# A change to a kernel

A Trainium2 kernel in raw Bass. Each change is traced through the code before it is run; then its result is given, and at the end why.

## The inputs

From the reference program:

~~~python
kernel_name = 'mk_prb_d2_jaxref_r4_bc7f5e'
~~~

The reference program's inputs, by name, type and shape:

~~~text
L0_attn_x: float32 [16, 512, 256]
L0_attn_Wq: float32 [256, 1024]
L0_attn_Wk: float32 [256, 256]
L0_attn_Wv: float32 [256, 256]
L0_attn_Wo: float32 [1024, 256]
L0_attn_polarity_direction: float32 [16]
L0_attn_gtp_gamma: float32 [16]
L0_ffn_g1: float32 [256]
L0_ffn_w_qkv: float32 [256, 768]
L0_ffn_w_o: float32 [256, 256]
L0_ffn_g2: float32 [256]
L0_ffn_w_router: float32 [256, 8]
L0_ffn_w1: float32 [8, 256, 512]
L0_ffn_w2: float32 [8, 512, 256]
L1_attn_w_qkv: float32 [768, 256]
L1_attn_w_out: float32 [256, 256]
L1_attn_b_out: float32 [256]
L1_ffn_W_r: float32 [256, 256]
L1_ffn_W_k: float32 [256, 256]
L1_ffn_W_v: float32 [256, 256]
L1_ffn_mu_r: float32 [256]
L1_ffn_mu_k: float32 [256]
~~~

## The kernel

This version passes the check below. Parts that the changes do not touch are left out, as marked.

~~~python
from contextlib import ExitStack
import concourse.bass as bass
from concourse import mybir
F32 = mybir.dt.float32
BF16 = mybir.dt.bfloat16
F16 = mybir.dt.float16
I32 = mybir.dt.int32
U32 = mybir.dt.uint32
ALU = mybir.AluOpType
ACT = mybir.ActivationFunctionType
AX = mybir.AxisListType
P = 128
B, T, D = 16, 512, 256
NT = T // P
NC = D // P
HS, DS = 16, 16
# ... lines 17 to 30 left out
QUERY = "hhhmml"
KEY = "hmlhmh"
# ... lines 33 to 37 left out
class Attention:
    def __init__(self, sem, name, heads):
        self.H = heads
# ... lines 41 to 52 left out
        self.out_copied = sem(name + "_out_copied")
# ... lines 54 to 58 left out
def pe_attention(pe, nc, A, R, scores, value, between):
    U, H, rows = A.units, A.H, A.rows
    lag = LOOK + 2
    for n in range(U + lag + H):
# ... lines 63 to 66 left out
        if 0 <= q < U // H:
            g, qt, _ = A.at(q * H)
            if share == 0:
                pe.wait_ge(A.copied_v, (q + 1) * H // 2)
                pe.wait_ge(A.copied_a, (q + 1) * H // 2)
                if qt == 0:
                    wait(pe, A.out_copied, g)
            nt = A.tiles(q * H)
            part = -(-nt // H)
            for j in range(share * part, min(nt, (share + 1) * part)):
                for i in range(H):
                    m = pe.matmul(R.OT[rows * i:rows * (i + 1), qt * P:(qt + 1) * P], value(g, i, j),
# ... lines 79 to 100 left out
def copy_unit(eng, copy, A, R, u, done):
# ... lines 102 to 105 left out
    copy(R.pts[:, q % 2, u % A.H, 0:n, :], R.PT[u % 2][:, 0:n * P].rearrange("p (j q) -> p j q", j=n)).then_inc(done, 1)
def dve_attention(dve, nc, A, R, bias_of, between):
    U, H = A.units, A.H
    per = NT * H
    for n in range(U + LATE + 2 + H):
# ... lines 111 to 124 left out
        if v >= per - 1 and (v + 1) % per == 0 and v < U:
            g = v // per
            dve.wait_ge(A.pv_ready, NT * (g + 1))
            nc.vector.tensor_copy(R.outT[:, g, :], R.OT[:, :]).then_inc(A.out_copied, 1)
            dve.wait_ge(A.out_copied, g + 1)
            dve.wait_ge(A.spread_ready, g + 1)
            nc.vector.tensor_tensor(R.outT[:, g, :], R.outT[:, g, :], R.SPREAD[:, :], ALU.mult).then_inc(A.out_ready, 1)
        if n < U:
            between(n)
def act_attention(act, nc, A, R, between):
    U = A.units
    for n in range(U + LATE):
# ... lines 137 to 143 left out
        if u >= 0 and u % 2 == 1:
            copy_unit(act, nc.scalar.copy, A, R, u, A.copied_a)
        if n < U:
            between(n)
class SmallSetup:
    QUERY = "hhhmml"
    KEY = "hmlhmh"
# ... lines 151 to 176 left out
    def high(self, act, a):
        for e in range(2):
            act.wait_ge(self.s.rot_ready, 2 * a + e + 1)
            self.nc.scalar.copy(self.R.parts[2 * a + e][:, 0, :], self.work[a][e]).then_inc(self.s.high_done, 1)
# ... lines 181 to 184 left out
    def mid(self, act, a):
        for e in range(2):
            act.wait_ge(self.s.rest_ready, 2 * a + e + 1)
            self.nc.scalar.copy(self.R.parts[2 * a + e][:, 1, :], self.work[a][2 + e]).then_inc(self.s.mid_done, 1)
# ... lines 189 to 193 left out
    def values(self, act):
        R, s = self.R, self.s
        for h in range(2):
            act.wait_ge(s.v_ready, 2 * h + 2)
            self.nc.scalar.copy(R.vpad[:, 2 * h:2 * h + 2, :, 0:DS], R.bank[4 + h][:, :].rearrange("p (t h d) -> p t h d", t=2, h=HS)).then_inc(s.v_done, 1)
    def stack(self, sp):
        R, s = self.R, self.s
        for a in range(2):
            for n, part in enumerate("hml"):
                for e in range(2):
                    sp.wait_ge((s.high_done, s.mid_done, s.low_done)[n], 2 * a + e + 1)
                    for slot, wanted in enumerate((self.QUERY, self.KEY)[a]):
                        if wanted == part:
                            row = DS * slot + DS // 2 * e
                            sp.dma_start((R.qs, R.ks)[a][row:row + DS // 2, :, :], R.parts[2 * a + e][:, n, :]).then_inc(s.stacked, 16)
# ... lines 209 to 227 left out
class SmallAttention:
    H = 4
    def __init__(self, sem, name, causal):
# ... lines 231 to 242 left out
        self.out_copied = sem(name + "_out_copied")
# ... lines 244 to 258 left out
def pe_small_attention(pe, nc, A, R, at_end=None, bank_free=None):
    H = A.H
    for n in range(A.units + SPREAD_LAG + 3):
# ... lines 262 to 293 left out
        if 0 <= q < A.quads:
            g, qt, _ = A.at(q * H)
            if share == 0:
                pe.wait_ge(A.exp_ready, (q + 1) * H)
                if qt == 0:
                    wait(pe, A.out_copied, g)
            nt = A.tiles(q * H)
            part = -(-nt // H)
            for j in range(share * part, min(nt, (share + 1) * part)):
                for i in range(H):
                    m = pe.matmul(R.OT[32 * i:32 * (i + 1), qt * P:(qt + 1) * P], R.vpad[:, j, g * H + i, :],
# ... lines 305 to 310 left out
        if g is not None:
            pe.wait_ge(A.out_copied, g + 1)
            wait(pe, A.out_ready, g)
            for t in range(NT):
                m = pe.matmul(R.SPREAD[:, t * H:(t + 1) * H], R.outT[:, g, t * P:(t + 1) * P], R.ident[:, DS:P:32], start=True, stop=True)
# ... lines 316 to 329 left out
def dve_small_attention(dve, nc, A, R, between=None):
    for n in range(A.units + SPREAD_LAG + 4):
# ... lines 332 to 341 left out
        if g is not None:
            dve.wait_ge(A.spread_ready, g + 1)
            nc.vector.tensor_tensor(R.outT[:, g, :], R.outT[:, g, :], R.SPREAD[:, :], ALU.mult).then_inc(A.out_ready, 1)
        if between and n < A.units:
            between(n)
def act_small_attention(act, nc, A, R):
    for n in range(A.units + SPREAD_LAG + 1):
        g = A.group_at(n, SPREAD_LAG)
        if g is not None:
            act.wait_ge(A.pv_ready, NT * (g + 1))
            nc.scalar.copy(R.outT[:, g, :], R.OT[:, :]).then_inc(A.out_copied, 1)
        q = A.quad_at(n, MAX_LAG)
        if q is not None:
            act.wait_ge(A.max_turned, q + 1)
            g, qt, _ = A.at(q * A.H)
            nc.scalar.copy(R.qs[96:128, g * A.H:(g + 1) * A.H, qt * P:(qt + 1) * P],
                           R.MAXT[96:128, 0:P * A.H // 2].bitcast(BF16).rearrange("p (h q) -> p h q", h=A.H)).then_inc(A.max_placed, 1)
        u = n - TURN_LAG
        if 0 <= u < A.units:
# ... lines 361 to 363 left out
            nc.scalar.activation(R.pts[:, q % 2, u % A.H, 0:w, :], R.bank[S_BANKS + u % T_BANKS][:, 0:w * P].rearrange("p (j q) -> p j q", j=w),
                                 ACT.Exp, scale=DS ** -0.5).then_inc(A.exp_ready, 1)
# ... lines 366 to 381 left out
def room_for_attention(R, sb, ps):
    R.bank = [ps(f"bank{i}", [P, 512], F32) for i in range(8)]
    R.S, R.PT, R.OT, R.SPREAD = R.bank[0:BANKS], R.bank[4:6], R.bank[6], R.bank[7]
# ... lines 385 to 397 left out
    R.w_o = sb("w_o", [P, 4, D], F32)
def load_padded_output_weights(sp, R, w, sem):
    v = w.rearrange("(g i d) n -> i d g n", g=4, i=4)
    for i in range(4):
        sp.dma_start(R.w_o[32 * i:32 * i + DS, :, :], v[i]).then_inc(sem, 16)
def dve_layer_norm(dve, nc, R, x, xn, sem, loaded, step):
    if step == 0:
        dve.wait_ge(loaded, 16)
# ... lines 406 to 427 left out
def layer0(nc, a, x1_d, xf_d, gt_d, K):
    ctx = ExitStack()
    with ctx:
        def sb(name, shape, dt):
            return ctx.enter_context(nc.sbuf_tensor("l0_" + name, shape, dt))
# ... lines 433 to 435 left out
        def sem(name):
            v = ctx.enter_context(nc.semaphore("l0_" + name))
            numbers.append(v.num)
            return v
# ... lines 440 to 466 left out
        R.outT = sb("outT", [P, 8, T], F32)
# ... lines 468 to 487 left out
        work0 = [small_work, [R.prob[:, 0, :], R.prob[:, 1, :], R.prob[:, 2, :], R.biased[:, 2, :]], small_work,
                 [R.outT[:, k, :] for k in range(4)], small_work]
        halves = [R.pts[:, k // 4, k % 4, :, :].rearrange("p j q -> p (j q)") for k in range(6)] + [R.outT[:, k, :] for k in range(4, 8)]
# ... lines 491 to 548 left out
        loaded = sem("loaded")
        setup = sem("setup")
# ... lines 551 to 562 left out
        with nc.Block() as block:
            @block.sync
            def _(sp):
                sp.wait_ge(setup, 1)
                load_padded_output_weights(sp, R, a["w_o"], loaded)
                sp.dma_start(R.w_qkv[:, :, :], a["w_qkv"].rearrange("(c p) n -> p c n", p=P)).then_inc(loaded, 16)
                sp.dma_start(w0[:, :, 256:1280], a["Wq"].rearrange("(c p) n -> p c n", p=P)).then_inc(loaded, 16)
                sp.dma_start(w0[:, :, 0:256], a["Wk"].rearrange("(c p) n -> p c n", p=P)).then_inc(loaded, 16)
                sp.dma_start(w0[:, :, 1280:1536], a["Wv"].rearrange("(c p) n -> p c n", p=P)).then_inc(loaded, 16)
                sp.dma_start(wo0[:, :, :], a["Wo"].rearrange("(c p) n -> p c n", p=P)).then_inc(loaded, 16)
                sp.dma_start(R.cos[:, :], a["cos_c"]).then_inc(loaded, 16)
                sp.dma_start(R.sin[:, :], a["sin_c"]).then_inc(loaded, 16)
                sp.dma_start(cos0[:, :], a["cos_0"]).then_inc(loaded, 16)
                sp.dma_start(sin0[:, :], a["sin_0"]).then_inc(loaded, 16)
                sp.dma_start(w_r[:, :, :], a["w_router"].rearrange("(c p) n -> p c n", p=P)).then_inc(loaded, 16)
                sp.dma_start(g1c[:, :], a["g1"].rearrange("(c p) -> p c", p=P), allow_slow_non_contiguous=True).then_inc(loaded, 16)
                sp.dma_start(g2b[:, :], a["g2"].partition_broadcast(P)).then_inc(loaded, 16)
                sp.dma_start(gamma[:, :], a["gamma"].partition_broadcast(P)).then_inc(s.pol_loaded, 16)
                sp.dma_start(pol[:, :], a["pol"].partition_broadcast(P)).then_inc(s.pol_loaded, 16)
                sp.wait_ge(loaded, 16 * 16)
            @block.gpsimd
            def _(pool):
                nc.gpsimd.memset(R.w_o[:, :, :], 0.0).then_inc(setup, 1)
                nc.gpsimd.memset(R.vpad[:, :, :, :], 1.0)
                nc.gpsimd.memset(R.max_parts[:, :, :, :], 0.0)
                nc.gpsimd.memset(R.outT[:, :, :], 0.0)
                nc.gpsimd.memset(xp[:, :, :], 0.0)
                nc.gpsimd.iota(iota8[:, :], [[1, E]], base=0, channel_multiplier=0, allow_small_or_imprecise_dtypes=True)
                nc.gpsimd.iota(ramp, [[-1, T]], base=T - P, channel_multiplier=1, allow_small_or_imprecise_dtypes=True).then_inc(setup, 1)
                nc.gpsimd.memset(K.scratch[:, 0:P], 0.0).then_inc(setup, 1)
                pool.wait_ge(setup, 3)
                nc.gpsimd.affine_select(out=K.scratch[:, 0:P], in_=K.scratch[:, 0:P], compare_op=ALU.is_ge, fill=MASK, base=0,
                                        pattern=[[-1, P]], channel_multiplier=1).then_inc(setup, 1)
                pool.wait_ge(setup, 4)
                nc.gpsimd.tensor_copy(R.mask_b[:, :], K.scratch[:, 0:P]).then_inc(setup, 1)
            @block.vector
            def _(dve):
                dve.wait_ge(setup, 5)
# ... lines 601 to 604 left out
                nc.vector.tensor_scalar(pol[:, :], pol[:, :], -1.0, 1.0, ALU.max, ALU.min).then_inc(setup, 1)
                dve.wait_ge(setup, 6)
                nc.vector.tensor_scalar(pol[:, :], pol[:, :], -ROOT / T, None, ALU.mult).then_inc(setup, 1)
                dve.wait_ge(setup, 7)
                n = 7
                for h in range(HQ):
                    dve.wait_ge(setup_a, h + 1)
                    nc.vector.tensor_tensor(decay, decay, causal01, ALU.mult).then_inc(setup, 1)
                    dve.wait_ge(setup, n + 1)
                    nc.vector.tensor_scalar(decay, decay, -1.0, -NEG * ROOT, ALU.add, ALU.mult).then_inc(setup, 1)
                    dve.wait_ge(setup, n + 2)
                    nc.vector.scalar_tensor_tensor(R.bias[:, h, :], ramp_pos, pol[:, h:h + 1], decay, ALU.mult, ALU.add).then_inc(setup, 1)
                    n += 3
            @block.scalar
            def _(act):
                for h in range(HQ):
                    act.wait_ge(setup, 7 + 3 * h)
# ... lines 622 to 625 left out
        def project_out(pe):
            for t in range(NT):
                for g in range(8):
                    m = pe.matmul(R.bank[6 + t // 2][:, (t % 2) * D:(t % 2 + 1) * D], R.outT[:, g, t * P:(t + 1) * P], wo0[:, g, :], start=g == 0, stop=g == 7)
# ... lines 630 to 661 left out
        def next_act_copy(act):
            for c in range(NC):
                act.wait_ge(s.xnT_ready, c + 1)
                nc.scalar.copy(xnT[:, c, :], R.bank[4 + c][:, :]).then_inc(s.xnT_copied, 1)
# ... lines 666 to 690 left out
        with nc.Fori(0, B) as b:
            with nc.Block() as block:
                @block.sync
                def _(sp):
                    small.stack(sp)
                    store_sum(sp, bass.ds((b + B - 1) % B, 1))
# ... lines 697 to 711 left out
                    sp.dma_start(x[:, :, :], a["x"][bass.ds((b + 1) % B, 1)].rearrange("b (t p) d -> p (b t) d", p=P)).then_inc(s.x_loaded, 16)
# ... lines 713 to 721 left out
                def _(pe):
# ... lines 723 to 740 left out
                    for t in range(NT):
                        for g in range(4):
                            m = pe.matmul(R.bank[t // 2][:, (t % 2) * D:(t % 2 + 1) * D], R.outT[:, g, t * P:(t + 1) * P], R.w_o[:, g, :], start=g == 0, stop=g == 3)
# ... lines 744 to 864 left out
                def _(act):
# ... lines 866 to 870 left out
                    for h in range(2):
                        act.wait_ge(s.v0_ready, 2 * h + 2)
                        nc.scalar.copy(v0[:, 2 * h:2 * h + 2, :, :], R.bank[h][:, :].rearrange("p (t k d) -> p t k d", t=2, k=HKV)).then_inc(s.v0_done, 1)
                    for c in range(NC):
                        act.wait_ge(s.xfT_ready, c + 1)
                        nc.scalar.copy(R.projT[:, c, :], R.bank[6 + c][:, :]).then_inc(s.xfT_copied, 1)
# ... lines 877 to 882 left out
                def _(pool):
                    nc.gpsimd.memset(R.vpad[:, :, 0:8, DS:32], 1.0).then_inc(s.ones_set, 1)
# ... lines 885 to 902 left out
        with nc.Block() as block:
# ... lines 904 to 910 left out
            def _(sp):
                store_sum(sp, slice(B - 1, B))
                sp.wait_ge(s.x1_stored, 16)
        nc.all_engine_barrier(sems_to_clear=range(lo, hi))
def experts(nc, a, x1_d, xf_d, gt_d, K):
    ctx = ExitStack()
    with ctx:
        def sb(name, shape, dt):
            return ctx.enter_context(nc.sbuf_tensor("moe_" + name, shape, dt))
        numbers = []
        def sem(name):
            v = ctx.enter_context(nc.semaphore("moe_" + name))
            numbers.append(v.num)
            return v
# ... lines 925 to 927 left out
        C = B
# ... lines 929 to 936 left out
        before = sb("before", [P, P], F32)
# ... lines 938 to 968 left out
        loaded, stored, pool_step, dve_step = sem("loaded"), sem("stored"), sem("pool_step"), sem("dve_step")
        counted, totals, turned, spread = sem("counted"), sem("totals"), sem("turned"), sem("spread")
# ... lines 971 to 976 left out
        with nc.Block() as block:
            @block.sync
            def _(sp):
                sp.dma_start(gates[:, :], gt_d.rearrange("e (c q) -> (e c) q", c=C)).then_inc(loaded, 16)
                sp.wait_ge(pool_step, 1)
                for st in range(3):
                    sp.dma_start(x1_d[B * T + st * P:B * T + st * P + sizes[st], :], zero[0:sizes[st], 0:D]).then_inc(stored, 16)
                sp.wait_ge(stored, 48)
            @block.gpsimd
            def _(pool):
# ... lines 987 to 999 left out
                nc.gpsimd.iota(spare[:, :], [[P, 3]], base=B * T, channel_multiplier=1, allow_small_or_imprecise_dtypes=True)
# ... lines 1001 to 1005 left out
            def _(dve):
# ... lines 1007 to 1013 left out
                dve.wait_ge(loaded, 16)
# ... lines 1015 to 1033 left out
                dve.sem_inc(spread, 1)
# ... lines 1035 to 1040 left out
                dve.sem_inc(spread, 1)
# ... lines 1042 to 1045 left out
                dve.sem_inc(spread, 1)
# ... lines 1047 to 1055 left out
            def _(pe):
# ... lines 1057 to 1060 left out
                pe.wait_ge(spread, 1)
                nc.tensor.matmul(bank[1][:, 0:1], same[:, :], count[:, 0:1], start=True, stop=True)
                nc.tensor.matmul(bank[1][:, 1:2], before[:, :], rank[:, T - 1:T], start=True, stop=True).then_inc(totals, 1)
                pe.wait_ge(spread, 2)
                nc.tensor.matmul(bank[2][:, 0:1], before[:, :], rank[:, T - 1:T], start=True, stop=True).then_inc(totals, 1)
                pe.wait_ge(spread, 3)
# ... lines 1067 to 1117 left out
        with nc.Fori(0, E) as e:
            with nc.Block() as block:
# ... lines 1120 to 1132 left out
                def _(act):
                    act.wait_ge(xeT_ready, 1)
                    for c in range(NC):
                        nc.scalar.copy(xeT[:, c, :], bank[3 + c][:, 0:CAP]).then_inc(xeT_copied, 1)
# ... lines 1137 to 1188 left out
class Ring:
# ... lines 1190 to 1203 left out
    def emptied(self, key):
        k, n, _ = self.at[key]
        return self.free[k], n + 1
def layer1(nc, a, x1_d, out_d, K):
    ctx = ExitStack()
    with ctx:
        def sb(name, shape, dt):
            return ctx.enter_context(nc.sbuf_tensor("l1_" + name, shape, dt))
# ... lines 1212 to 1214 left out
        def sem(name):
            v = ctx.enter_context(nc.semaphore("l1_" + name))
            numbers.append(v.num)
            return v
        H, QUADS = 4, HS * NT // 4
        UNITS = HS * NT
        SB = 2
        TURN, LT, PV = 3, 11, 5
        ident, ident_b, minus_half = K.ident, K.ident_b, K.minus_half
        bank = [ps(f"bank{i}", [P, 512], F32) for i in range(8)]
        S, TB, OT, MAXT = bank[0:2], bank[2:4], bank[4], bank[5]
        pts = sb("pts", [P, 2, H, NT, P], F32)
        max_parts = sb("max_parts", [P, 2, P], BF16)
        neg_max = sb("neg_max", [P, 2 * UNITS], F32)
        max_rest = sb("max_rest", [P, 2, H], F32)
        recip = sb("recip", [P, 2, NT * H], F32)
        wide = sb("wide", [P, 2, T], F32)
        vpad = [sb(f"vpad{k}", [P, NT, HS, 32], F32) for k in range(2)]
# ... lines 1233 to 1242 stand in the diff
        b_out = sb("b_out", [P, D], F32)
        x = [sb(f"x{k}", [P, NT, D], F32) for k in range(2)]
        xn = sb("xn", [P, NT, D], F32)
        total = [sb(f"total{k}", [P, NT, D], F32) for k in range(2)]
        gate = sb("gate", [P, NT, D], F32)
        stats = sb("stats", [P, NT, 6], F32)
        moments = sb("moments", [P, NT, 2], F32)
        rstd = sb("rstd", [P, NT], F32)
        var = sb("var", [P, NT], F32)
        xnT = sb("xnT", [P, NC, T + 1], F32)
        mixT = sb("mixT", [P, 2, NC, T], F32)
# ... lines 1254 to 1257 left out
        s = Room()
        s.scores_ready, s.max_ready, s.split, s.max_turned, s.max_placed, s.t_ready, s.exp_ready, s.pv_ready, s.out_copied = (
            sem(n) for n in ("scores_ready", "max_ready", "split", "max_turned", "max_placed", "t_ready", "exp_ready", "pv_ready", "out_copied"))
        s.w_ready = sem("w_ready")
        W = Ring(bank[6:8], s.w_ready, [sem("w_free0"), sem("w_free1")])
        s.loaded, s.setup = sem("loaded"), sem("setup")
        s.x_loaded = [sem("x_loaded0"), sem("x_loaded1")]
        s.ln, s.pow_done = sem("ln"), sem("pow_done")
        s.rot_ready, s.high_done, s.rest_ready, s.mid_done, s.low_done = (sem(n) for n in ("rot_ready", "high_done", "rest_ready", "mid_done", "low_done"))
        s.stacked = [sem("stacked0"), sem("stacked1")]
# ... lines 1268 to 1276 stand in the diff
        def there(c):
            return 0 <= c < B
        with nc.Block() as block:
# ... lines 1280 to 1288 stand in the diff
                sp.dma_start(cos[:, :], a["cos_1"]).then_inc(s.loaded, 16)
                sp.dma_start(sin[:, :], a["sin_1"]).then_inc(s.loaded, 16)
# ... lines 1291 to 1300 stand in the diff
                                        channel_multiplier=1).then_inc(s.setup, 1)
                pool.wait_ge(s.setup, 3)
                nc.gpsimd.affine_select(out=ones_of[:, :], in_=ones_of[:, :], compare_op=ALU.is_ge, fill=0.0, base=98, pattern=[[3, H]],
                                        channel_multiplier=-1).then_inc(s.setup, 1)
                pool.wait_ge(s.setup, 4)
                for k in range(2):
                    for g in range(HS // H):
                        nc.gpsimd.tensor_copy(ks[k][96:128, g * H:(g + 1) * H, :], ones_of[96:128, :].unsqueeze(2).to_broadcast([32, H, T])).then_inc(s.setup, 1)
                pool.wait_ge(s.setup, 12)
                for k in range(2):
                    nc.gpsimd.memset(vpad[k][:, :, :, :], 1.0)
                nc.gpsimd.memset(max_parts[:, :, :], 0.0)
# ... lines 1313 to 1319 stand in the diff
            @block.tensor
            def _(pe):
                def scores(n):
                    b, g, qt, i = at(n)
                    h = g * H + i
                    if n % UNITS == 0:
                        pe.wait_ge(s.stacked[b % 2], 16 * 24 * (b // 2 + 1))
                    wait(pe, s.max_ready, n - SB + 1)
                    nc.tensor.matmul(S[n % SB][:, :], qs[b % 2][0:96, h, qt * P:(qt + 1) * P], ks[b % 2][0:96, h, :],
                                     start=True, stop=True).then_inc(s.scores_ready, 1)
                def turn(q):
# ... lines 1331 to 1343 left out
                def values_of(q):
                    b, g, qt, _ = at(q * H)
                    pe.wait_ge(s.exp_ready, (q + 1) * H)
                    if qt == 0:
                        wait(pe, s.out_copied, q // NT)
                    if q % QUADS == 0:
                        for half in range(2):
                            pe.wait_ge(*W.emptied(("v", b, half)))
                    for j in range(NT):
                        for i in range(H):
                            m = nc.tensor.matmul(OT[32 * i:32 * (i + 1), qt * P:(qt + 1) * P], vpad[b % 2][:, j, g * H + i, :], pts[:, q % 2, i, j, :],
                                                 start=j == 0, stop=j == NT - 1)
                    m.then_inc(s.pv_ready, 1)
                def fill_xT(c, half):
                    pe.wait_ge(s.ln, LN_STEPS * (c + 1))
                    to, free, n = W.take(("xT", c, half), pe_next())
                    wait(pe, free, n)
                    for t in range(NT):
                        m = nc.tensor.transpose(to[:, t * P:(t + 1) * P], xn[:, t, half * P:(half + 1) * P], ident[:, :])
                    m.then_inc(s.w_ready, 1)
                def fill_qk(c, k):
                    if k == 0:
                        for d in range(NC):
                            pe.wait_ge(*W.emptied(("xT", c, d)))
                    to, free, n = W.take(("qk", c, k), pe_next())
                    wait(pe, free, n)
                    for d in range(NC):
                        m = nc.tensor.matmul(to[:, :], w_qkv[:, d, k * P:(k + 1) * P], xnT[:, d, 1:T + 1], start=d == 0, stop=d == NC - 1)
                    m.then_inc(s.w_ready, 1)
                def fill_v(c, half):
                    to, free, n = W.take(("v", c, half), pe_next())
                    wait(pe, free, n)
                    for t in (2 * half, 2 * half + 1):
                        for d in range(NC):
                            m = nc.tensor.matmul(to[:, (t % 2) * D:(t % 2 + 1) * D], xnT[:, d, 1 + t * P:1 + (t + 1) * P], w_qkv[:, d, 2 * D:3 * D],
                                                 start=d == 0, stop=d == NC - 1)
                    m.then_inc(s.w_ready, 1)
                def fill_key(c, k):
                    pe.wait_ge(s.mix_ready, 4 * c + 2)
                    to, free, n = W.take(("key", c, k), pe_next())
                    wait(pe, free, n)
                    for d in range(NC):
                        m = nc.tensor.matmul(to[:, :], w_rkv[:, 1, d, k * P:(k + 1) * P], mixT[:, 1, d, :], start=d == 0, stop=d == NC - 1)
                    m.then_inc(s.w_ready, 1)
                def fill_rec(c, half):
                    pe.wait_ge(s.mix_ready, 4 * c + 4)
                    to, free, n = W.take(("rec", c, half), pe_next())
                    wait(pe, free, n)
                    for t in (2 * half, 2 * half + 1):
                        for d in range(NC):
                            m = nc.tensor.matmul(to[:, (t % 2) * D:(t % 2 + 1) * D], mixT[:, 0, d, t * P:(t + 1) * P], w_rkv[:, 0, d, :],
                                                 start=d == 0, stop=d == NC - 1)
                    m.then_inc(s.w_ready, 1)
                def fill_val(c, half):
                    pe.wait_ge(s.key_done, 2 * c + 2)
                    to, free, n = W.take(("val", c, half), pe_next())
                    wait(pe, free, n)
                    for t in (2 * half, 2 * half + 1):
                        for d in range(NC):
                            m = nc.tensor.matmul(to[:, (t % 2) * D:(t % 2 + 1) * D], prevT[:, 1, d, t * P:(t + 1) * P], w_rkv[:, 2, d, :],
                                                 start=d == 0, stop=d == NC - 1)
                    m.then_inc(s.w_ready, 1)
                def fill_sums(b, g):
                    pe.wait_ge(s.out_copied, NT * b + g + 1)
                    to, free, n = W.take(("sums", b, g), pe_next())
                    wait(pe, free, n)
                    for t in range(NT):
                        m = nc.tensor.transpose(to[:, t * P:(t + 1) * P], outT[:, g, t * P:(t + 1) * P], ident[:, :])
                    m.then_inc(s.w_ready, 1)
                def fill_spread(b, g):
                    pe.wait_ge(s.widened, NT * b + g + 1)
                    to, free, n = W.take(("spread", b, g), pe_next())
                    wait(pe, free, n)
                    for t in range(NT):
# ... lines 1418 to 1430 stand in the diff
                for n in range(FIRST, LAST):
                    f, r = n // UNITS, n % UNITS
                    c = f + 1
                    if 0 <= n < B * UNITS:
                        scores(n)
                    q = n - (H - 1) - TURN
                    if q % H == 0 and 0 <= q < B * UNITS:
                        turn(q // H)
                    u = n - LT
                    if 0 <= u < B * UNITS:
                        turned_scores(u)
                    q = n - LT - PV
                    if q % H == 0 and 0 <= q < B * UNITS:
                        values_of(q // H)
                    if there(f - 1):
                        if r == 2:
                            fill_spread(f - 1, 2)
                        if r == 15:
# ... lines 1449 to 1458 stand in the diff
                    if there(c):
                        if r == 0:
                            fill_qk(c, 0)
                        if r == 4:
                            fill_qk(c, 1)
                        if r == 6:
                            fill_qk(c, 2)
                        if r == 8:
                            fill_qk(c, 3)
                        if r in (12, 14):
# ... lines 1469 to 1475 stand in the diff
                        if r in (40, 43):
                            fill_val(c, (r - 40) // 3)
                    if there(c + 1) and r in (53, 56):
                        fill_xT(c + 1, (r - 53) // 3)
            @block.vector
            def _(dve):
                def row_max(n):
                    dve.wait_ge(s.scores_ready, n + 1)
                    nc.vector.tensor_reduce(neg_max[:, n % (2 * UNITS):n % (2 * UNITS) + 1], S[n % SB][:, :], AX.X, ALU.max,
                                            negate=True).then_inc(s.max_ready, 1)
                def products(c, k):
# ... lines 1487 to 1493 left out
                    nc.vector.tensor_tensor(w[3 - e][:, :], W.bank(key)[:, :], sin[:, :], ALU.mult).then_inc(W.emptied(key)[0], 1)
# ... lines 1495 to 1498 left out
                def reciprocals(b, g):
                    key = ("sums", b, g)
                    dve.wait_ge(s.w_ready, W.count(key))
                    nc.vector.reciprocal(recip[:, g % 2, :], W.bank(key)[:, DS::32]).then_inc(W.emptied(key)[0], 1)
                def normalize(b, g):
                    key = ("spread", b, g)
                    dve.wait_ge(s.w_ready, W.count(key))
                    nc.vector.tensor_tensor(outT[:, g, :], outT[:, g, :], W.bank(key)[:, :], ALU.mult).then_inc(W.emptied(key)[0], 1)
                def add_out(b, half):
                    key = ("out", b, half)
                    to = total[b % 2][:, 2 * half:2 * half + 2, :]
                    dve.wait_ge(s.w_ready, W.count(key))
                    dve.wait_ge(s.total_ready, 2 * b + half + 1)
                    nc.vector.tensor_tensor(to, W.bank(key)[:, :].rearrange("p (t d) -> p t d", t=2), to, ALU.add).then_inc(W.emptied(key)[0], 1)
                def gate_values(c, half):
# ... lines 1514 to 1517 left out
                    nc.vector.tensor_tensor(g, W.bank(key)[:, :].rearrange("p (t d) -> p t d", t=2), g, ALU.mult).then_inc(W.emptied(key)[0], 1)
# ... lines 1519 to 1535 left out
                def copy_xT(c):
# ... lines 1537 to 1539 left out
                    nc.vector.tensor_copy(xnT[:, 1, 1:T + 1], W.bank(key)[:, :]).then_inc(W.emptied(key)[0], 1)
                for n in range(FIRST, LAST):
                    f, r = n // UNITS, n % UNITS
                    c = f + 1
                    if 0 <= n < B * UNITS:
                        row_max(n)
                    if there(f - 1):
                        if r == 0:
                            reciprocals(f - 1, 2)
                        if r == 3:
                            normalize(f - 1, 2)
                        if r == 16:
# ... lines 1552 to 1559 stand in the diff
                        if r in (35, 51):
                            normalize(f, (r - 35) // 16)
                    if there(c):
                        if r == 1:
                            products(c, 0)
                        if r == 5:
                            products(c, 1)
                        if r == 7:
                            products(c, 2)
                        if r == 9:
                            products(c, 3)
# ... lines 1571 to 1576 left out
                    if there(c + 1):
# ... lines 1578 to 1586 left out
            def _(act):
                def place(q):
                    b, g, qt, _ = at(q * H)
                    act.wait_ge(s.max_turned, q + 1)
                    nc.scalar.copy(qs[b % 2][96:128, g * H:(g + 1) * H, qt * P:(qt + 1) * P],
                                   MAXT[96:128, 0:P // 2].bitcast(BF16).unsqueeze(1).to_broadcast([32, H, P])).then_inc(s.max_placed, 1)
                def exponentials(u):
                    q = u // H
                    act.wait_ge(s.t_ready, u + 1)
                    wait(act, s.pv_ready, q - 1)
                    nc.scalar.activation(pts[:, q % 2, u % H, :, :], TB[u % 2][:, :].rearrange("p (j q) -> p j q", j=NT),
                                         ACT.Exp, scale=DS ** -0.5).then_inc(s.exp_ready, 1)
# ... lines 1599 to 1606 stand in the diff
                        act.wait_ge(s.stacked[(c - 1) % 2], 16 * 24 * ((c - 1) // 2 + 1))
                    nc.scalar.copy(parts[k][:, 0, :], turned[k // 2][k % 2][:, :]).then_inc(s.high_done, 1)
                def mid(c, k):
                    act.wait_ge(s.rest_ready, 4 * c + k + 1)
                    nc.scalar.copy(parts[k][:, 1, :], turned[k // 2][2 + k % 2][:, :]).then_inc(s.mid_done, 1)
                def copy_v(c, half):
                    key = ("v", c, half)
                    act.wait_ge(s.w_ready, W.count(key))
                    wait(act, s.pv_ready, QUADS * (c - 1))
                    nc.scalar.copy(vpad[c % 2][:, 2 * half:2 * half + 2, :, 0:DS],
                                   W.bank(key)[:, :].rearrange("p (t h d) -> p t h d", t=2, h=HS)).then_inc(W.emptied(key)[0], 1)
                def previous(c, k, d):
                    act.wait_ge(*W.emptied(("xT", c, d)))
# ... lines 1620 to 1623 left out
                def relu(c, k):
# ... lines 1625 to 1627 left out
                    nc.scalar.activation(prevT[:, 0, k, :], W.bank(key)[:, :], ACT.Relu).then_inc(W.emptied(key)[0], 1)
                def tanh(c, half):
                    key = ("rec", c, half)
                    act.wait_ge(s.w_ready, W.count(key))
                    wait(act, s.summed, 2 * (c - 1) + 2)
                    nc.scalar.activation(gate[:, 2 * half:2 * half + 2, :], W.bank(key)[:, :].rearrange("p (t d) -> p t d", t=2),
                                         ACT.Tanh, scale=0.5).then_inc(W.emptied(key)[0], 1)
                def copy_xT(c):
# ... lines 1636 to 1638 left out
                    nc.scalar.copy(xnT[:, 0, 1:T + 1], W.bank(key)[:, :]).then_inc(W.emptied(key)[0], 1)
                for n in range(FIRST, LAST):
                    f, r = n // UNITS, n % UNITS
                    c = f + 1
                    q = n - (H - 1) - TURN
                    if q % H == 0 and 0 <= q < B * UNITS:
                        place(q // H)
                    u = n - LT
                    if 0 <= u < B * UNITS:
                        exponentials(u)
                    if there(f - 1) and r == 13:
# ... lines 1650 to 1655 stand in the diff
                        if r in (8, 9):
                            high(c, r - 8)
                        if r in (11, 12):
                            high(c, r - 9)
                        if r in (14, 16):
                            copy_v(c, (r - 14) // 2)
                        if r in (15, 17):
                            mid(c, (r - 15) // 2)
                        if r in (18, 19):
# ... lines 1665 to 1672 stand in the diff
            def _(pool):
                def split(q):
                    b = q // QUADS
                    k = (b % 2) * UNITS + q % QUADS * H
                    m = neg_max[:, k:k + H]
                    rest = max_rest[:, q % 2, :]
                    to = max_parts[:, q % 2, 96:96 + 3 * H].rearrange("p (i n) -> p n i", n=3)
                    pool.wait_ge(s.max_ready, (q + 1) * H)
                    wait(pool, s.max_turned, q - 1)
                    nc.gpsimd.tensor_copy(to[:, 0, :], m).then_inc(s.split, 1)
                    pool.wait_ge(s.split, 4 * q + 1)
                    nc.gpsimd.tensor_tensor(rest, m, to[:, 0, :], ALU.subtract).then_inc(s.split, 1)
                    pool.wait_ge(s.split, 4 * q + 2)
                    nc.gpsimd.tensor_copy(to[:, 1, :], rest).then_inc(s.split, 1)
                    pool.wait_ge(s.split, 4 * q + 3)
                    nc.gpsimd.tensor_tensor(to[:, 2, :], rest, to[:, 1, :], ALU.subtract).then_inc(s.split, 1)
                def rotate(c, a2):
                    w = turned[a2]
                    for e in range(2):
                        pool.wait_ge(*W.emptied(("qk", c, 2 * a2 + e)))
# ... lines 1693 to 1704 left out
                def widen(b, g):
                    pool.wait_ge(*W.emptied(("sums", b, g)))
                    nc.gpsimd.tensor_copy(wide[:, g % 2, :].rearrange("p (u d) -> p u d", d=32),
                                          recip[:, g % 2, :].unsqueeze(2).to_broadcast([P, NT * H, 32])).then_inc(s.widened, 1)
                def square(c, k):
                    pool.wait_ge(*W.emptied(("key", c, k)))
                    nc.gpsimd.tensor_tensor(prevT[:, 1, k, :], prevT[:, 0, k, :], prevT[:, 0, k, :], ALU.mult).then_inc(s.key_done, 1)
                def sigmoid(c, half):
                    g = gate[:, 2 * half:2 * half + 2, :]
                    pool.wait_ge(*W.emptied(("rec", c, half)))
                    nc.gpsimd.tensor_scalar(g, g, 0.5, 0.5, ALU.mult, ALU.add).then_inc(s.gate_done, 1)
                def sum_up(c, half):
                    to = total[c % 2][:, 2 * half:2 * half + 2, :]
                    pool.wait_ge(*W.emptied(("val", c, half)))
                    if c > 1:
                        pool.wait_ge(s.stored[c % 2], 16 * (c // 2))
                    nc.gpsimd.tensor_tensor(to, gate[:, 2 * half:2 * half + 2, :], x[c % 2][:, 2 * half:2 * half + 2, :], ALU.add).then_inc(s.summed, 1)
                def add_bias(c, half):
                    to = total[c % 2][:, 2 * half:2 * half + 2, :]
                    pool.wait_ge(s.summed, 2 * c + half + 1)
                    nc.gpsimd.tensor_tensor(to, to, b_out[:, :].unsqueeze(1).to_broadcast([P, 2, D]), ALU.add).then_inc(s.total_ready, 1)
                for n in range(FIRST, LAST):
                    f, r = n // UNITS, n % UNITS
                    c = f + 1
                    q = n - (H - 1)
                    if q % H == 0 and 0 <= q < B * UNITS:
                        split(q // H)
                    if there(f - 1):
# ... lines 1733 to 1736 left out
                    if there(f) and r in (33, 49):
                        widen(f, (r - 33) // 16)
                    if there(c):
                        if r == 6:
                            rotate(c, 0)
                        if r == 10:
                            rotate(c, 1)
                        if r == 12:
                            rest(c, 0)
                        if r == 14:
                            rest(c, 1)
                        if r == 18:
                            low(c, 0)
                        if r == 20:
# ... lines 1751 to 1758 stand in the diff
                            add_bias(c, r - 49)
                    if there(c + 1) and r == 30:
                        pool.wait_ge(s.ln, LN_STEPS * (c + 1) + 2 * NT + 1)
                        nc.gpsimd.tensor_tensor(rstd[:, :], var[:, :], minus_half[:, :], ALU.pow).then_inc(s.pow_done, 1)
            @block.sync
            def _(sp):
                def load_x(c):
                    wait(sp, s.summed, 2 * (c - 1))
                    sp.dma_start(x[c % 2][:, :, :], x1_d[c * T:(c + 1) * T, :].rearrange("(t p) d -> p t d", p=P)).then_inc(s.x_loaded[c % 2], 16)
                def stack(c, part, side):
                    done = (s.high_done, s.mid_done, s.low_done)[part]
                    to, order = ((qs, QUERY), (ks, KEY))[side]
                    for e in range(2):
                        sp.wait_ge(done, 4 * c + 2 * side + e + 1)
                        for slot in range(6):
                            if order[slot] == "hml"[part]:
                                row = DS * slot + DS // 2 * e
                                sp.dma_start(to[c % 2][row:row + DS // 2, :, :], parts[2 * side + e][:, part, :]).then_inc(s.stacked[c % 2], 16)
                def store(b):
                    for half in range(2):
                        sp.wait_ge(*W.emptied(("out", b, half)))
                    sp.dma_start(out_d[b:b + 1].rearrange("b (t p) d -> p (b t) d", p=P), total[b % 2][:, :, :]).then_inc(s.stored[b % 2], 16)
# ... lines 1781 to 1793 stand in the diff
                sp.wait_ge(s.stored[1], 16 * (B // 2))
def two_layers(nc, a, out_d):
    x1_d = nc.dram_tensor("x1", (B * T + CAP, D), F32).ap()
    xf_d = nc.dram_tensor("xf", (B, T, D), F32).ap()
    gt_d = nc.dram_tensor("gt", (E, B * T), F32).ap()
    ctx = ExitStack()
    with ctx:
        ident = ctx.enter_context(nc.sbuf_tensor("ident", [P, P], F32))
        ident_b = ctx.enter_context(nc.sbuf_tensor("ident_b", [P, P], BF16))
        scratch = ctx.enter_context(nc.sbuf_tensor("scratch", [P, P], F32))
        minus_half = ctx.enter_context(nc.sbuf_tensor("minus_half", [P, NT], F32))
# ... lines 1805 to 1827 left out
        layer0(nc, a, x1_d[0:B * T, :].rearrange("(b t) d -> b t d", b=B), xf_d, gt_d, K)
        experts(nc, a, x1_d, xf_d, gt_d, K)
        layer1(nc, a, x1_d, out_d, K)
def rotary_tables():
# ... lines 1832 to 1838 left out
    for n, freq in (("0", f(1.0) / np.power(f(10000.0), np.arange(half0, dtype=f) / f(half0))),
                    ("c", np.power(f(10000.0), f(-2.0) * (np.arange(DS // 2, dtype=f) / f(DS)))),
                    ("1", f(1.0) / np.power(f(10000.0), np.arange(0, DS, 2, dtype=f) / f(DS)))):
# ... lines 1842 to 1846 left out
def pairs_apart(w, interleaved):
    import numpy as np
    qk = w[:, 0:2 * D]
    if interleaved:
        qk = qk.reshape(D, 2, HS, DS // 2, 2).transpose(0, 1, 4, 3, 2)
    else:
        qk = qk.reshape(D, 2, HS, 2, DS // 2).transpose(0, 1, 3, 4, 2)
# ... lines 1854 to 1862 left out
def kernel(**inputs):
# ... lines 1864 to 1869 left out
    arrays = {
        "x": lay("L0_attn_x"), "Wq": halves_apart(lay("L0_attn_Wq")), "Wk": key_halves_apart(lay("L0_attn_Wk")), "Wv": lay("L0_attn_Wv"), "Wo": lay("L0_attn_Wo"),
        "pol": lay("L0_attn_polarity_direction"), "gamma": lay("L0_attn_gtp_gamma"), "g1": lay("L0_ffn_g1"),
        "w_qkv": pairs_apart(lay("L0_ffn_w_qkv"), True), "w_o": lay("L0_ffn_w_o"), "g2": lay("L0_ffn_g2"), "w_router": lay("L0_ffn_w_router"),
        "w1": lay("L0_ffn_w1"), "w2": lay("L0_ffn_w2"), "w_qkv1": pairs_apart(lay("L1_attn_w_qkv", True), False), "w_out": lay("L1_attn_w_out", True),
# ... lines 1875 to 1880 left out
    out_d = nc.dram_tensor("out", (B, T, D), F32, kind="ExternalOutput").ap()
# ... lines 1882 to 1884 left out
~~~

## The check

Each version is built for the chip and then run in the instruction-level simulator with its race detector on. The run must end, and the outputs must be finite and agree with the reference within bounds. A version can fail by a data race, a semaphore race, a deadlock, NaN or inf, wrong values, a read of memory that it has not written, or a refusal by the build. The simulator fills memory that was never written with NaN and refuses most reads of bytes that still belong to an earlier tile.

## Change 1, to the kernel above

~~~diff
--- before.py
+++ after.py
@@ -1233,10 +1233,11 @@
         qs = [sb(f"qs{k}", [P, HS, T], BF16) for k in range(2)]
         ks = [sb(f"ks{k}", [P, HS, T], BF16) for k in range(2)]
         outT = sb("outT", [P, 4, T], F32)
+        packed = sb("packed", [P, NC, T], F32)
         cos = sb("cos", [P, T], F32)
         sin = sb("sin", [P, T], F32)
         w_qkv = sb("w_qkv", [P, NC, 3 * D], F32)
-        w_o = sb("w_o", [P, 4, D], F32)
+        w_o = sb("w_o", [P, NC, D], F32)
         w_rkv = sb("w_rkv", [P, 3, NC, D], F32)
         mu = sb("mu", [P, 2, NC], F32)
         one_mu = sb("one_mu", [P, 2, NC], F32)
@@ -1268,9 +1269,10 @@
         s.prev_ready, s.mix_ready, s.key_done, s.gate_done, s.summed, s.total_ready = (
             sem(n) for n in ("prev_ready", "mix_ready", "key_done", "gate_done", "summed", "total_ready"))
         s.widened = sem("widened")
+        s.packed = sem("packed")
         s.stored = [sem("stored0"), sem("stored1")]
         lo, hi = K.sem_range(numbers)
-        FIRST, LAST = -2 * UNITS, B * UNITS + 32
+        FIRST, LAST = -2 * UNITS, B * UNITS + 40
         LN_STEPS = 3 * NT + 1
         def at(u):
             return u // UNITS, u % UNITS // (NT * H), u // H % NT, u % H
@@ -1280,9 +1282,7 @@
             @block.sync
             def _(sp):
                 sp.wait_ge(s.setup, 1)
-                v = a["w_out"].rearrange("(g i d) n -> i d g n", g=4, i=4)
-                for i in range(4):
-                    sp.dma_start(w_o[32 * i:32 * i + DS, :, :], v[i]).then_inc(s.loaded, 16)
+                sp.dma_start(w_o[:, :, :], a["w_out"].rearrange("(c p) n -> p c n", p=P)).then_inc(s.loaded, 16)
                 sp.dma_start(w_qkv[:, :, :], a["w_qkv1"].rearrange("(c p) n -> p c n", p=P)).then_inc(s.loaded, 16)
                 for k, n in enumerate(("W_r", "W_k", "W_v")):
                     sp.dma_start(w_rkv[:, k, :, :], a[n].rearrange("(c p) n -> p c n", p=P)).then_inc(s.loaded, 16)
@@ -1291,10 +1291,10 @@
                 sp.dma_start(mu[:, 0, :], a["mu_r"].rearrange("(c p) -> p c", p=P), allow_slow_non_contiguous=True).then_inc(s.loaded, 16)
                 sp.dma_start(mu[:, 1, :], a["mu_k"].rearrange("(c p) -> p c", p=P), allow_slow_non_contiguous=True).then_inc(s.loaded, 16)
                 sp.dma_start(b_out[:, :], a["b_out"].partition_broadcast(P)).then_inc(s.loaded, 16)
-                sp.wait_ge(s.loaded, 16 * 13)
+                sp.wait_ge(s.loaded, 16 * 10)
             @block.gpsimd
             def _(pool):
-                nc.gpsimd.memset(w_o[:, :, :], 0.0).then_inc(s.setup, 1)
+                pool.sem_inc(s.setup, 1)
                 nc.gpsimd.memset(ones_of[:, :], 1.0).then_inc(s.setup, 1)
                 pool.wait_ge(s.setup, 2)
                 nc.gpsimd.affine_select(out=ones_of[:, :], in_=ones_of[:, :], compare_op=ALU.is_ge, fill=0.0, base=-96, pattern=[[-3, H]],
@@ -1313,7 +1313,7 @@
                 nc.gpsimd.memset(xnT[:, :, 0:1], 0.0)
             @block.vector
             def _(dve):
-                dve.wait_ge(s.loaded, 16 * 13)
+                dve.wait_ge(s.loaded, 16 * 10)
                 nc.vector.tensor_scalar(one_mu[:, :, :], mu[:, :, :], -1.0, 1.0, ALU.mult, ALU.add)
         nc.all_engine_barrier(sems_to_clear=range(lo, hi))
         with nc.Block() as block:
@@ -1418,13 +1418,13 @@
                         m = nc.tensor.transpose(to[:, t * P:(t + 1) * P], wide[:, g % 2, t * P:(t + 1) * P], ident[:, :])
                     m.then_inc(s.w_ready, 1)
                 def fill_out(b, half):
-                    for g in range(4):
-                        pe.wait_ge(*W.emptied(("spread", b, g)))
+                    pe.wait_ge(s.packed, 16 * 16 * (b + 1))
                     to, free, n = W.take(("out", b, half), pe_next())
                     wait(pe, free, n)
                     for t in (2 * half, 2 * half + 1):
-                        for g in range(4):
-                            m = nc.tensor.matmul(to[:, (t % 2) * D:(t % 2 + 1) * D], outT[:, g, t * P:(t + 1) * P], w_o[:, g, :], start=g == 0, stop=g == 3)
+                        for d in range(NC):
+                            m = nc.tensor.matmul(to[:, (t % 2) * D:(t % 2 + 1) * D], packed[:, d, t * P:(t + 1) * P], w_o[:, d, :],
+                                                 start=d == 0, stop=d == NC - 1)
                     m.then_inc(s.w_ready, 1)
                 def pe_next():
                     return W.total % 2
@@ -1449,10 +1449,10 @@
                             fill_sums(f - 1, 3)
                         if r == 18:
                             fill_spread(f - 1, 3)
-                        if r in (20, 22):
-                            fill_out(f - 1, (r - 20) // 2)
+                        if r in (29, 31):
+                            fill_out(f - 1, (r - 29) // 2)
                     if there(f):
-                        if r in (31, 47, 63):
+                        if r in (32, 47, 63):
                             fill_sums(f, (r - 31) // 16)
                         if r in (34, 50):
                             fill_spread(f, (r - 34) // 16)
@@ -1469,7 +1469,7 @@
                             fill_v(c, (r - 12) // 2)
                         if r in (24, 26):
                             fill_key(c, (r - 24) // 2)
-                        if r == 28:
+                        if r == 33:
                             fill_rec(c, 0)
                         if r == 36:
                             fill_rec(c, 1)
@@ -1552,8 +1552,8 @@
                             reciprocals(f - 1, 3)
                         if r == 19:
                             normalize(f - 1, 3)
-                        if r in (21, 23):
-                            add_out(f - 1, (r - 21) // 2)
+                        if r in (30, 32):
+                            add_out(f - 1, (r - 30) // 2)
                     if there(f):
                         if r in (32, 48):
                             reciprocals(f, (r - 32) // 16)
@@ -1599,8 +1599,15 @@
                 def copy_out(b, g):
                     act.wait_ge(s.pv_ready, QUADS * b + NT * (g + 1))
                     if b > 0:
+                        act.wait_ge(s.packed, 16 * 4 * (4 * (b - 1) + g + 1))
+                    nc.scalar.copy(outT[:, g, :], OT[:, :]).then_inc(s.out_copied, 1)
+                def pack(b, g):
+                    act.wait_ge(*W.emptied(("spread", b, g)))
+                    if b > 0 and g == 0:
                         act.wait_ge(s.w_ready, W.count(("out", b - 1, 1)))
-                    nc.scalar.copy(outT[:, g, :], OT[:, :]).then_inc(s.out_copied, 1)
+                    for i in range(H):
+                        row = 64 * (g % 2) + DS * i
+                        act.dma_start(packed[row:row + DS, g // 2, :], outT[32 * i:32 * i + DS, g, :]).then_inc(s.packed, 16)
                 def high(c, k):
                     act.wait_ge(s.rot_ready, 4 * c + k + 1)
                     if k == 0 and c > 0:
@@ -1650,6 +1657,10 @@
                         copy_out(f - 1, 3)
                     if there(f) and r in (29, 45, 61):
                         copy_out(f, (r - 29) // 16)
+                    if there(f - 1) and r in (5, 21):
+                        pack(f - 1, 2 + (r - 5) // 16)
+                    if there(f) and r in (37, 53):
+                        pack(f, (r - 37) // 16)
                     if there(c):
                         if 1 < r < 6:
                             previous(c, 1 - (r - 2) // 2, r % 2)
@@ -1665,8 +1676,8 @@
                             mid(c, r - 16)
                         if r in (25, 27):
                             relu(c, (r - 25) // 2)
-                        if r in (30, 37):
-                            tanh(c, (r - 30) // 7)
+                        if r in (35, 38):
+                            tanh(c, (r - 35) // 3)
                     if there(c + 1) and r == 54:
                         copy_xT(c + 1)
             @block.gpsimd
@@ -1751,8 +1762,8 @@
                             low(c, 1)
                         if r in (26, 28):
                             square(c, (r - 26) // 2)
-                        if r in (32, 38):
-                            sigmoid(c, (r - 32) // 6)
+                        if r in (36, 39):
+                            sigmoid(c, (r - 36) // 3)
                         if r in (45, 47):
                             sum_up(c, (r - 45) // 2)
                         if r in (49, 50):
@@ -1781,13 +1792,13 @@
                 load_x(0)
                 for f in range(-1, B + 1):
                     c = f + 1
+                    if there(c + 1):
+                        load_x(c + 1)
                     if there(c):
                         wait(sp, s.t_ready, UNITS * (c - 1))
                         for part in range(3):
                             for side in range(2):
                                 stack(c, part, side)
-                    if there(c + 1):
-                        load_x(c + 1)
                     if there(f - 1):
                         store(f - 1)
                 sp.wait_ge(s.stored[0], 16 * (B // 2))
~~~

### Trace

1. The hunks, in the diff's order:
- `packed` [P, 2, 512] F32 is new; `w_o` goes from 4 blocks to 2.
- Semaphore `s.packed` is added; LAST ends 40 steps past `B * UNITS`.
- `w_o` loads in one DMA; the `loaded` totals become 10; a memset becomes `pool.sem_inc`.
- `fill_out` waits on `s.packed` and contracts `packed` with `w_o`.
- PE moves out to r=29/31, sums to 32, rec to 33; DVE moves `add_out` to 30/32.
- ACT: `copy_out` waits on `s.packed`; `pack` issues four DMAs per group, at r=37, 53, 5, 21.
- ACT tanh moves to 35/38 and Pool sigmoid to 36/39; SP issues `load_x` before the stacks.

2. Are packed rows and weights in the same order? Group g, head i, feature d is flat row 64g+16i+d. `w_out` viewed as "(c p) n" puts it at c=g//2, p=64(g%2)+16i+d. `row = 64 * (g % 2) + DS * i` with `packed[row:row + DS, g // 2, :]` is the same place. For g=3, i=3 the rows are 112..127 of block 1. Sixteen DMAs cover all 128 rows of both blocks, so no unwritten byte is read, and the padding rows of `outT` no longer enter. Both DMA sides are SBUF with partitions in dim 0, issued from ACT, which the Trainium skill's DMA page allows.

3. Setup counts. The loads are w_o 1, w_qkv 1, w_rkv 3, cos and sin 2, mu 2, b_out 1: ten, matching `16 * 10`. The old total had four w_o loads, hence 13. `pool.sem_inc(s.setup, 1)` stands in for the memset's increment, so the waits at 2, 3, 4 and 12 keep their values. SP's wait at 1 guards no memset now, since `w_o` is fully overwritten. This closes.

4. Space. `packed` adds 4096 bytes per partition and `w_o` gives back 2048, a growth of 2 KiB. The buffers at 1254 to 1257 are left out, so the total cannot be formed.

5. Ring order. Takes around the moved slots are key 24/26, out 29/31, sums 32, rec 33, spread 34, rec 36. `out` at 29 needs the slot of key 0, freed by relu at 25. Sums at 32 needs out 0, freed by `add_out` at 30. Rec at 33 needs out 1, freed by `add_out` at 32. Spread at 34 needs sums, freed by `reciprocals` at 32, with `widen` at 33. Rec at 36 needs rec 0, freed by tanh at 35. `(r - 31) // 16` for r=32, 47, 63 gives 0, 1, 2. No consumer stands behind its own producer; no cycle here.

6. Does `fill_out` hang on `pack`? For b=0 it waits for 256 at f=1, r=29. ACT has issued pack(0,0) at f=0 r=37, (0,1) at r=53, (0,2) at f=1 r=5 and (0,3) at r=21. Each waits on `W.emptied(("spread", b, g))`, freed by normalize at 35, 51, 3 and 19. Sixteen DMAs give 256. For b=15 these steps fall at f=16; the loop reaches r=39 there, so r=32's `add_out` runs. The tail closes.

7. Is `packed` overwritten early? pack(b,0) waits on `s.w_ready` for out (b-1,1). PE matmuls complete in program order, so both halves have read `packed`; groups 1 to 3 follow on ACT. When `fill_out(b)` waits at 256(b+1), no later pack has been issued, so that wait needs every increment and is exact.

8. SP. `load_x(c+1)` waits on `summed` at 2c, which is sum_up(c-1), itself needing store(c-3). That store ends SP's iteration for c-1, before the present one. Moving the load ahead of the stacks adds no cycle.

9. Does the wait in `copy_out` prove that its own group's DMAs have finished reading `outT`? The line is `act.wait_ge(s.packed, 16 * 4 * (4 * (b - 1) + g + 1))`. For copy_out(1,0), at f=1 r=29, the value is 64. By then ACT has issued pack(0,0), (0,1), (0,2) and (0,3), all on this one semaphore: 256 increments can arrive while the wait wants 64. The Trainium skill's DMA page says completion is not FIFO per issuing engine, and that a shared semaphore can reach a threshold through a later DMA's early engine completions. Thus 64 can be made up partly by increments of pack(0,1) to (0,3) while a DMA of pack(0,0) still reads `outT[:, 0, :]`.

10. Does another line order pack(0,0) first? ACT's copy_out(0,1), (0,2) and (0,3) have b=0 and skip the wait. `pack` itself never waits on `s.packed`. The only full wait is PE's `fill_out` at r=29. copy_out(1,0) needs `pv_ready` 20, the fourth quad of b=1: q=76 in unit numbers, and n = 76+11+5 = 92, that is r=28, before `fill_out` at r=29 in PE order. That `pv_ready` therefore carries no knowledge of `s.packed`. The removed wait on `w_ready` of out (b-1,1) did follow the reads; nothing printed takes its place exactly.

11. A middle trip, b=8: copy_out(8,0) waits for 64*29=1856 with 64*32=2048 issued, and PE's last exact observation is 1792. The threshold again lies between, with four groups possibly outstanding. For b=15 the value is 3648 with 3840 issued. By contrast copy_out(b,1) needs a quad whose PV is at r=44, after `fill_out(b-1)`, so it is covered; the same holds for g=2 and g=3. The fault is in g=0 alone, at fifteen batches.

12. Weighing. Layout, counts, ring order and tail close. The wait in `copy_out` for g=0 is a threshold on one DMA semaphore that increments of different outstanding DMAs can meet, and the write of `outT` behind it rests on that wait alone. In time, many steps part pack(0,0) from it, so values would likely come out right, but the ordering is not proved. The forecast is a semaphore race reported at that wait, ahead of the data race it would imply on `outT`. The space total stays a smaller unknown.

Verdict before the run: it fails with a semaphore race (chance of passing: 27 in 100).

### Result

The version failed with a semaphore race.

~~~text
SemaphoreRace: Activation (I-23344) waits for semaphore $235 l1_packed >= 64, which can be met by Activation (I-23070) (incremented it to 16), Activation (I-23071) (incremented it to 32), Activation (I-23072) (incremented it to 48), Activation (I-23073) (incremented it to 64) and also by Activation (I-23304) (incremented it to 208), Activation (I-23305) (incremented it to 224), Activation (I-23306) (incremented it to 240), Activation (I-23307) (incremented it to 256): on hardware the wait may pass after either.
~~~

## Trying a fix

Steps 9 and 10 found it: I-23344 is `copy_out(1, 0)` waiting for 64, I-23070 to I-23073 are the DMAs of `pack(0, 0)`, and I-23304 to I-23307 those of `pack(0, 3)`. Waiting on `w_ready` for `out` (b-1, 1) follows `fill_out`'s exact wait for all sixteen.

~~~diff
--- before.py
+++ after.py
@@ -1600,5 +1600,5 @@
                     act.wait_ge(s.pv_ready, QUADS * b + NT * (g + 1))
                     if b > 0:
-                        act.wait_ge(s.packed, 16 * 4 * (4 * (b - 1) + g + 1))
+                        act.wait_ge(s.w_ready, W.count(("out", b - 1, 1)))
                     nc.scalar.copy(outT[:, g, :], OT[:, :]).then_inc(s.out_copied, 1)
                 def pack(b, g):
~~~

PE has seen all 256 * b increments before that matmul, so every read of `outT` by the packs is ordered. The new risk is a cycle: ACT at r=29 now needs PE at r=31. There `turned_scores` handles u=20; its bank likely needs exponential 18, issued by ACT at r=29 before `copy_out`. The sums at r=32 come later. No semaphore or space is added; left-out waits remain the main doubt. Chance of passing: 87 in 100.

The patched version passed the check.

The run confirms that the restored wait ends the race without a deadlock; the patched version was not run on a chip. It cures the fault but orders more than needed: `copy_out(b, 0)` needs `pack(b - 1, 0)` alone, yet waits for the second half of the output matmuls of batch b-1, issued at r=31. The packing stays. No other printed place needs mending, as `fill_out` waits for all increments issued.

## Why change 1 failed

The deciding rule, which the message applies and the Trainium skill's DMA page states: completion is not FIFO per issuing engine, so a shared DMA semaphore can reach a threshold through later transfers. Before the change, PE's output matmuls read `outT` directly, and `copy_out` waited on `w_ready` for the last of them.

A chip could be harmed too (not run): four fast engines posting sixteen increments each make 64 while a slow engine still reads `outT[:, 0, :]`, which the copy then overwrites.

The trace in hindsight. The forecast before the run was right. Steps 9 and 10 decided it, and both hold. Step 9 counts all four packs as able to feed the wait; the message names only the increments to 64 and those from 208 to 256. The run settles step 4's open total: the failing version was built. The patched version has the same ring order, setup counts and row layout, so steps 2, 3, 5, 6 and 8 hold in the simulator. No second fault was named; the data race on `outT` that step 12 expected behind the wait is not in the message.

To carry over. When a change makes a wait test a partial count of a semaphore raised by several DMAs, look at every increment that the wait does not count. Such an increment is safe when it is ordered after the wait, or after the increments that the wait counts. If it is ordered after neither, the wait does not prove that the counted transfers have completed.
